# A change to a kernel

A Trainium2 kernel in raw Bass. Each change is traced through the code before it is run; then its result is given, and at the end why.

## The inputs

From the reference program:

~~~python
kernel_name = 'mk_decoder_postln_d1_seqx_r4_0f22d7'
~~~

The reference program's inputs, by name, type and shape:

~~~text
x: float32 [4, 512, 512]
ctx_2048: float32 [4, 512, 512]
L0_attn_conv_w: float32 [8192, 1, 4]
L0_attn_w_qkv: float32 [512, 8192]
L0_attn_w_z: float32 [512, 4096]
L0_attn_w_b: float32 [512, 32]
L0_attn_w_a: float32 [512, 32]
L0_attn_w_out: float32 [4096, 512]
L0_attn_dt_bias: float32 [32]
L0_attn_A_log: float32 [32]
L0_attn_norm_w: float32 [128]
L0_xattn_w: float32 [512]
L0_xattn_u: float32 [512]
L0_ffn_A: float32 [64, 16, 512]
L0_ffn_B: float32 [64, 512, 16]
L0_ffn_W: float32 [512, 512]
L0_ffn_bias: float32 [512]
~~~

## The kernel

This version passes the check below. Parts that the changes do not touch are left out, as marked.

~~~python
from contextlib import ExitStack
import numpy as np
import concourse.bass as bass
from concourse import mybir
F32 = mybir.dt.float32
F32R = mybir.dt.float32r
ALU = mybir.AluOpType
ACT = mybir.ActivationFunctionType
AXX = mybir.AxisListType.X
B, S, D = 4, 512, 512
HV, HK, DH = 32, 16, 128
HJ = HV // HK
C = 128
NC = S // C
KT = D // 128
TAPS = 4
NT = B * NC
NA, NR, TOPK = 64, 16, 4
AR = NA * NR
Q = 32
# ... lines 21 to 33 stand in the diff
    yst by_token stats2 rstd2 x2 turned2 x2T
    arrows sq vec n2 m8 i8 idx pick route chosen v zz
    biased zT_in zT base product sum stats3 rstd3 yn""".split()
def decoder_kernel(nc, a, out):
    with ExitStack() as ctx:
        t, names = {}, []
        def sb(scope, name, *shape, dtype=F32):
            full = f"{name}_{len(names)}"
            names.append(full)
            t[name] = scope.enter_context(nc.sbuf_tensor(full, list(shape), dtype))
            return t[name]
        def sems(scope, wanted):
            return {n: scope.enter_context(nc.semaphore(f"{n}_{len(names)}")) for n in wanted}
        dram = lambda name, shape: nc.dram_tensor(name, shape, F32, kind="Internal").ap()
        scratch = {"decay": dram("decay_scratch", (HV, B * S)), "ends": dram("ends_scratch", (HV, NT))}
        banks = [ctx.enter_context(nc.psum_tensor(f"bank{i}", [128, 512], F32)) for i in range(8)]
        sb(ctx, "acc", 128, B, NC, D)
# ... lines 51 to 57 stand in the diff
            with ExitStack() as prep:
                sb(prep, "wab", 128, KT, 2 * HV)
                sb(prep, "xT", 128, NC, KT, B, C)
                sb(prep, "stack", 2 * HV, B * S)
                for name in ("yrow", "ex", "wr", "lg"):
                    sb(prep, name, HV, B * S)
                for name in ("dt", "negA"):
                    sb(prep, name, HV, 1)
                sb(prep, "ends", HV, NT)
                setup(nc, a, t, banks, scratch, sems(prep, SETUP_SEMS))
# ... lines 68 to 81 stand in the diff
                             ("xn0", D), ("xn1", D), *((f"{n}{i}", S + 1) for n in "opq" for i in range(2)),
                             *((f"{n}{i}", S) for n in ("d1_", "d2_", "d3_", "d4_", "ev") for i in range(2)),
                             ("ffn_A", KT, AR), ("ffn_B", 8, D), ("ffn_W", KT, D), ("bias", D), ("iota", NA),
                             ("y0", D), ("y1", D), ("yst0", KT, C), ("yst1", KT, C),
                             *((f"x2_{i}", D) for i in range(NC)), *((f"x2T{i}", KT, C) for i in range(NC)),
                             ("z0", AR), ("z1", AR), ("zT", 8, C), ("vec0", AR), ("vec1", AR), ("n2", NA), ("m8", 8), ("idx", 8),
                             ("route", NA), ("v", NR), ("sn0", 16), ("sn1", 16), ("sm0", 16), ("sm1", 16)):
            sb(ctx, name, 128, *shape)
        sb(ctx, "i8", 128, 8, dtype=mybir.dt.uint32)
        tail(nc, a, t, banks, out, sems(ctx, TAIL_SEMS))
def setup(nc, a, t, banks, scratch, on):
    stack, yrow, ex, wr, lg, negA = (t[n] for n in ("stack", "yrow", "ex", "wr", "lg", "negA"))
    chunks = lambda r: r[:].rearrange("p (n c) -> p n c", c=C)
    def sync(sp):
        def load(dst, src, sem):
            sp.dma_start(dst, src).then_inc(on[sem], 16)
# ... lines 98 to 105 left out
        sp.wait_ge(on["others"], 1)
        sp.dma_start(scratch["decay"], ex[:]).then_inc(on["d_scratch"], 16)
        sp.wait_ge(on["ends"], 1)
        sp.dma_start(scratch["ends"], t["ends"][:]).then_inc(on["d_scratch"], 16)
        sp.wait_ge(on["d_in"], 64)
        sp.wait_ge(on["d_scratch"], 32)
# ... lines 112 to 115 left out
    def tensor(pe):
# ... lines 117 to 122 left out
        pe.wait_ge(on["betas"], B)
# ... lines 124 to 128 left out
    def scalar(act):
        for b in range(B):
# ... lines 131 to 133 left out
            act.activation(yrow[:, s], banks[b][0:HV, :], ACT.Identity, bias=t["dt"][:]).then_inc(on["yrow"], 1)
            act.activation(stack[HV:2 * HV, s], banks[b][HV:2 * HV, :], ACT.Sigmoid).then_inc(on["betas"], 1)
        act.wait_ge(on["yrow"], B)
        act.activation(ex[:], yrow[:], ACT.Abs).then_inc(on["exs"], 1)
        act.wait_ge(on["exs"], 1)
        act.activation(ex[:], ex[:], ACT.Exp, scale=-1.0).then_inc(on["exs"], 1)
# ... lines 140 to 143 left out
        act.activation(ex[:], yrow[:], ACT.Exp, scale=negA[:]).then_inc(on["exs"], 1)
        for h in range(2):
            act.wait_ge(on["tokens"], h + 1)
            act.activation(t["tok"][:, 2 * h:2 * h + 2, :, :].rearrange("p b c n -> p (b c n)"), banks[4 + h][:],
                           ACT.Copy).then_inc(on["tok_copied"], 1)
    def vector(dve):
# ... lines 150 to 153 left out
        dve.tensor_scalar(negA[:], negA[:], -1.0, None, ALU.mult).then_inc(on["gates"], 1)
# ... lines 155 to 165 left out
        dve.tensor_tensor(lg[:], lg[:], wr[:], ALU.mult).then_inc(on["gates"], 1)
        dve.wait_ge(on["gates"], 7)
        dve.tensor_tensor(lg[:], lg[:], ex[:], ALU.mult).then_inc(on["gates"], 1)
# ... lines 169 to 177 left out
        dve.tensor_tensor_scan(stack[0:HV, :], ex[:], wr[:], 0.0, ALU.mult, ALU.add).then_inc(on["cums"], 1)
        dve.wait_ge(on["cums"], 1)
        dve.tensor_copy(t["ends"][:].rearrange("p (c b) -> p b c", c=NC),
                        stack[0:HV, :].rearrange("p (b c s) -> p b c s", b=B, c=NC)[:, :, :, C - 1]).then_inc(on["ends"], 1)
# ... lines 182 to 187 left out
def attention(nc, a, t, banks, scratch, on):
    decay_rows = scratch["decay"].rearrange("(h j) (b c s) -> c h j b s", j=HJ, b=B, c=NC)
    ends_rows = scratch["ends"].rearrange("(h j) (c b) -> c h j b", j=HJ, b=B)
    tok = t["tok"][:].rearrange("p b c (k h j) -> p b c k h j", k=2, j=HJ)
    eye = t["eye4"][:, 0, :]
    by2 = lambda ap: ap.rearrange("p (b j) -> p b j", j=HJ)
    rows = lambda q: slice(Q * q, Q * q + Q)
# ... lines 195 to 207 stand in the diff
    def sync(sp):
        def fetch_w(h, k):
            if 4 * h + k >= 2:
                sp.wait_ge(on["w_lo"], 4 * h + k - 1)
            sp.dma_start(t["w_raw"][:, k % 2], a["w_proj"][h, :, k]).then_inc(on[f"d_w{k % 2}"], 16)
# ... lines 213 to 221 stand in the diff
                sp.dma_start(t["x_raw"][:].rearrange("p k b t -> p (k b t)"), a["x_chunks"][n % NC]).then_inc(on["d_x"], 16)
                if n % NC == 0:
                    fetch_w(n // NC, 0)
                    fetch_w(n // NC, 1)
            if 0 <= p < NS and p % NC == 0:
                if p:
                    sp.wait_ge(on["tap"], 12 * p)
                sp.dma_start(t["convw"][:], a["conv_w"][p // NC]).then_inc(on["d_conv"], 16)
            if 0 <= p < NS:
                if p:
                    sp.wait_ge(on["E"], 2 * p)
                sp.dma_start(t["decay"][:].rearrange("p j b s -> p j (b s)"),
# ... lines 234 to 245 stand in the diff
                if k == 0:
                    if s:
                        pe.wait_ge(on["xf"], s)
                    pe.wait_ge(on["silu"], 4 * s + 2)
                elif s:
                    pe.wait_ge(on["U_done"], s)
                for b in range(B):
                    mm = pe.transpose(solve_bank(k)[:, b * C:(b + 1) * C], two("kq", s)[:, b, k, :], eye)
# ... lines 254 to 270 left out
        def x_part(s, n):
            x8 = blocks8(solve_bank(0))
            pe.wait_ge(on["Tc"], 5 * s + n + 1)
# ... lines 274 to 282 left out
        def y_part(s, n):
            y8 = blocks8(solve_bank(1))
            pe.wait_ge(on["Xc"], 5 * s + n + 1)
            pe.wait_ge(on["Uc"], 5 * s + n + 1)
# ... lines 287 to 292 left out
        def join_a(s):
            x64 = by_unit(solve_bank(0))
            pe.wait_ge(on["T64"], s + 1)
            for u in range(8):
                mm = pe.matmul(x64[hi, u], lhsT=M8[lo, u, hi], rhs=T64[:, u, :], start=True, stop=True)
            mm.then_inc(on["XF"], 1)
        def join_b(s):
            u64, U = by_unit(solve_bank(1)), two("U", s)
            pe.wait_ge(on["xf"], s + 1)
            pe.wait_ge(on["Y4_read"], s + 1)
            for u in range(8):
                mm = pe.matmul(u64[lo, u], lhsT=xf[hi, u, :], rhs=U[hi, u, hi], start=True, stop=True)
            mm.then_inc(on["UF"], 1)
        def read(s):
            if s % NC == 0:
                return
            kq = two("kq", s)
            for half in range(2):
                pe.wait_ge(on["acc"], 4 * (s - 1) + half + 1)
                if half == 0:
# ... lines 313 to 319 stand in the diff
                mm.then_inc(on["KS"], 1)
            for half in range(2):
                pe.wait_ge(on["acc"], 4 * (s - 1) + half + 3)
                for i in range(2):
                    b = 2 * half + i
                    mm = pe.matmul(banks[6 + half][:, i * 256:(i + 1) * 256], lhsT=kq[:, b, 1, :], rhs=St[:, b], start=True, stop=True)
                mm.then_inc(on["QS"], 1)
        def delta(s):
            rhs, U = R if s % NC else two("Vn", s), two("U", s)
            for half in range(2):
                if s % NC:
                    pe.wait_ge(on["R"], 2 * later(s) + half + 1)
                else:
                    if s:
                        pe.wait_ge(on["acc"], 4 * (s - 1) + half + 1)
                    pe.wait_ge(on["Vn"], 2 * s + 2)
                pe.wait_ge(on["U_done"], s + 1)
                for i in range(4):
                    u = 4 * half + i
                    mm = pe.matmul(banks[4 + half][:, i * C:(i + 1) * C], lhsT=U[:, u, :], rhs=rhs[:, u // HJ, u % HJ], start=True, stop=True)
                mm.then_inc(on["TR"], 1)
        def output(s):
            P = two("P", s)
            for half in range(2):
                if s % NC:
                    pe.wait_ge(on["O_state"], 2 * later(s) + half + 1)
                elif s:
                    pe.wait_ge(on["acc"], 4 * (s - 1) + half + 3)
                pe.wait_ge(on["Dl"], 2 * s + half + 1)
                pe.wait_ge(on["P"], 2 * s + 2)
                for i in range(4):
                    b, j = divmod(4 * half + i, HJ)
# ... lines 352 to 360 stand in the diff
                mm.then_inc(on["SD"], 1)
        def turn(s):
            for j in range(HJ):
                pe.wait_ge(on["og"], 2 * s + j + 1)
                pe.wait_ge(on["on"], s + 1)
                for b in range(B):
                    mm = pe.transpose(banks[6 + j][:, b * C:(b + 1) * C], R[:, b, j], eye)
# ... lines 368 to 381 stand in the diff
                pe.wait_ge(on["y"], 4 * s + j - 1)
            elif s:
                pe.wait_ge(on["z_read"], 2 * (s - 1) + j + 1)
            if j == 0:
                pe.wait_ge(on["x_lo"], 4 * s + 4)
                pe.wait_ge(on["w_lo"], 4 * (s // NC) + 4)
            for i, (k, p, q) in enumerate(TERMS):
                mm = pe.matmul(banks[j % 2][:].rearrange("p (b t) -> p b t", b=B), lhsT=t[f"w_{p}"][:, k, j, :], rhs=t[f"x_{q}"][:, k],
                               start=i == 0, stop=i == len(TERMS) - 1)
            mm.then_inc(on["proj"], 1)
        def gate(s, b):
# ... lines 393 to 395 left out
            for n, (k, p, q) in enumerate(TERMS):
                mm = pe.matmul(banks[half][:, i * 256:(i + 1) * 256], lhsT=t[f"x_{p}"][:, k, b, :], rhs=t[f"w_{q}"][:, k, 4:6, :],
                               start=n == 0, stop=n == len(TERMS) - 1)
            if i == 1:
                mm.then_inc(on["z"], 1)
        for r in range(-2, NS):
            state, solve, ahead = r >= 0, 0 <= r + 1 < NS, r + 2 < NS
# ... lines 403 to 452 left out
            if solve:
                y_part(r + 1, 4)
            if state:
                out(r, 0)
            if solve:
                join_a(r + 1)
            if state:
                out(r, 1)
                out(r, 2)
            if solve:
                join_b(r + 1)
            if state:
                out(r, 3)
    def scalar(act):
        def lengths_kq(s):
            K = two("K", s)
            for k in range(2):
# ... lines 470 to 483 stand in the diff
                act.wait_ge(on["v_turned"], 2 * s + j + 1)
                act.wait_ge(on["nk"], s + 1)
                if s >= 2:
                    act.wait_ge(on["TR"], 2 * (s - 2) + 2)
                for b in range(B):
                    op = act.activation(two("Vn", s)[:, b, j], solve_bank(j)[:, b * C:(b + 1) * C], ACT.Copy, scale=nk(s)[:, b:b + 1])
                op.then_inc(on["Vn"], 1)
        def join_a(s):
# ... lines 492 to 494 left out
            act.activation(xf[hi].rearrange("p u s -> p (u s)"), solve_bank(0)[hi, :], ACT.Copy, scale=-1.0).then_inc(on["xf"], 1)
        def join_b(s):
            act.wait_ge(on["UF"], s + 1)
            act.activation(two("U", s)[lo, :, hi], by_unit(solve_bank(1))[lo], ACT.Copy).then_inc(on["U_done"], 1)
        def read(s):
            if s % NC == 0:
                return
            for half in range(2):
                act.wait_ge(on["QS"], 2 * later(s) + half + 1)
                act.wait_ge(on["cum"], s + 1)
                act.wait_ge(on["on"], s)
                for i in range(4):
                    u = 4 * half + i
                    op = act.activation(O[:, u // HJ, u % HJ], banks[6 + half][:, i * C:(i + 1) * C], ACT.Copy, scale=cum(s)[:, u:u + 1])
                op.then_inc(on["O_state"], 1)
        def delta(s):
            for half in range(2):
                act.wait_ge(on["TR"], 2 * s + half + 1)
# ... lines 513 to 519 stand in the diff
                op.then_inc(on["Dl"], 1)
        def update(s):
# ... lines 522 to 535 stand in the diff
                op = act.activation(De[:, u // HJ, u % HJ], O[:, u // HJ, u % HJ], ACT.Square, accum_out=t["ss"][:, u:u + 1])
            op.then_inc(on["ss"], 1)
        def normed(s):
            act.wait_ge(on["ron"], s + 1)
            act.wait_ge(on["TR"], 2 * s + 2)
            if s:
                act.wait_ge(on["on_turned"], 2 * s)
            for u in range(8):
                op = act.activation(R[:, u // HJ, u % HJ], O[:, u // HJ, u % HJ], ACT.Copy, scale=t["ron"][:, u:u + 1])
            op.then_inc(on["on"], 1)
        def turn(s):
            for j in range(HJ):
# ... lines 548 to 554 stand in the diff
            act.wait_ge(on["proj"], 4 * s + j + 1)
            act.wait_ge(on["halo"], 4 * s + j + 1)
            act.activation(xb[:, :, TAPS - 1:], bank[:].rearrange("p (b t) -> p b t", b=B), ACT.Copy).then_inc(on["xb"], 1)
            act.wait_ge(on["d_conv"], 16 * (s // NC + 1))
            if 4 * s + j >= 2:
                act.wait_ge(on["silu"], 4 * s + j - 1)
            act.activation(y, bank[:], ACT.Copy, scale=t["convw"][:, j, TAPS - 1:]).then_inc(on["y"], 1)
        def silu(s, j):
            kq, y3 = two("kq", s), t["conv"][:, j % 2].rearrange("p (b t) -> p b t", b=B)
            act.wait_ge(on["tap"], 12 * s + 3 * j + 3)
            if j < 2:
                if s >= 2:
                    act.wait_ge(on["gram"], 2 * (s - 2) + 2)
                    if (s - 2) % NC:
                        act.wait_ge(on["QS"], 2 * (later(s - 2) + 1))
# ... lines 570 to 575 left out
        def gate(s, half):
            act.wait_ge(on["z"], 2 * s + half + 1)
            if s >= 2:
                act.wait_ge(on["og"], 2 * (s - 2) + 2)
            act.activation(two("sz", s)[:, 2 * half:2 * half + 2].rearrange("p b j d -> p (b j d)"), banks[half][:],
                           ACT.Silu).then_inc(on["z_read"], 1)
        def split(s, k):
            if s:
                act.wait_ge(on["z"], 2 * s)
            if s % NC == 0:
                act.wait_ge(on[f"d_w{k % 2}"], 16 * (2 * (s // NC) + k // 2 + 1))
                act.activation(t["w_hi"][:, k], t["w_raw"][:, k % 2], ACT.Copy).then_inc(on["w_hi"], 1)
            act.wait_ge(on["d_x"], 16 * (s + 1))
            act.activation(t["x_hi"][:, k], t["x_raw"][:, k], ACT.Copy).then_inc(on["x_hi"], 1)
        for r in range(-3, NS):
            state, solve, ahead, fresh = r >= 0, 0 <= r + 1 < NS, 0 <= r + 2 < NS, r + 3 < NS
            if solve:
                lengths_kq(r + 1)
            if state:
                read(r)
            if ahead:
                project(r + 2, 0)
            if state:
                delta(r)
            if solve:
                by_token(r + 1)
            if ahead:
# ... lines 603 to 608 stand in the diff
                lengths(r)
            if ahead:
                project(r + 2, 2)
                silu(r + 2, 1)
                project(r + 2, 3)
# ... lines 614 to 619 stand in the diff
            if state:
                turn(r)
            if ahead:
                gate(r + 2, 1)
            if fresh:
                split(r + 3, 0)
            if solve:
                join_a(r + 1)
            if fresh:
                split(r + 3, 1)
                split(r + 3, 2)
            if solve:
                join_b(r + 1)
            if fresh:
                split(r + 3, 3)
    def vector(dve):
        def decays(s):
            dve.wait_ge(on["d_decay"], 16 * (s + 1))
            for j in range(HJ):
                dve.tensor_tensor_scan(t["E"][:, j].rearrange("p b s -> p (b s)"), t["decay"][:, j].rearrange("p b s -> p (b s)"),
                                       t["eye4"][:].rearrange("p b s -> p (b s)"), 0.0, ALU.mult, ALU.add).then_inc(on["E"], 1)
            for j in range(HJ):
                dve.wait_ge(on["E"], 2 * s + j + 1)
                dve.tensor_copy(by2(last(s))[:, :, j], t["E"][:, j, :, C - 1]).then_inc(on["last"], 1)
        def read(s):
            if s % NC == 0:
                return
            for half in range(2):
                dve.wait_ge(on["KS"], 2 * later(s) + half + 1)
                dve.wait_ge(on["Vn"], 2 * s + 2)
                dve.wait_ge(on["ncum"], s + 1)
                dve.wait_ge(on["on_turned"], 2 * s)
# ... lines 652 to 655 left out
                op.then_inc(on["R"], 1)
        def gram(s):
            h, c = divmod(s, NC)
            dve.wait_ge(on["squares"], 2 * s + 2)
            if s >= 2:
                dve.wait_ge(on["ron"], s - 1)
                dve.wait_ge(on["Vn"], 2 * (s - 2) + 2)
            dve.tensor_scalar(n2(s), t["sums"][:], EPS_NORM, None, ALU.add).then_inc(on["n2"], 1)
            dve.wait_ge(on["n2"], s + 1)
            dve.reciprocal(r2(s), n2(s)).then_inc(on["r2"], 1)
            dve.tensor_copy(by2(cum(s)), tok[:, :, c, 0, h]).then_inc(on["cum"], 1)
            dve.wait_ge(on["r2"], s + 1)
            dve.tensor_tensor(by2(cf(s)), tok[:, :, c, 1, h], r2(s)[:, 0:4].unsqueeze(2).broadcast_to([128, B, HJ]), ALU.mult).then_inc(on["cf"], 1)
            dve.wait_ge(on["cum"], s + 1)
            dve.tensor_scalar(ncum(s), cum(s), -1.0, None, ALU.mult).then_inc(on["ncum"], 1)
            dve.tensor_scalar(by2(wq(s)), r2(s)[:, 4:8].unsqueeze(2).broadcast_to([128, B, HJ]), 1.0 / DH, None, ALU.mult).then_inc(on["wq"], 1)
            for half in range(2):
# ... lines 673 to 682 left out
                        op = dve.scalar_tensor_tensor(out=t["M"][:, b, j], in0=b4[:, i, 0], scalar=cf(s)[:, 2 * b + j:2 * b + j + 1],
                                                      in1=t["E"][:, j, b], op0=ALU.mult, op1=ALU.mult)
                op.then_inc(on["M"], 1)
                if half == 0 and s >= 2:
                    dve.wait_ge(on["PD"], 2 * (s - 2) + 2)
# ... lines 688 to 690 left out
        def blocks(s):
            dve.wait_ge(on["M"], 2 * s + 2)
# ... lines 693 to 696 left out
            dve.tensor_tensor(Tc[:], Tc[:], level(0), ALU.mult).then_inc(on["Nc"], 1)
            dve.wait_ge(on["Nc"], 2 * s + 2)
            dve.tensor_tensor(Tc[:], Tc[:], level(5), ALU.add).then_inc(on["Tc"], 1)
        def x_part(s, n):
            x8 = blocks8(solve_bank(0))
            dve.wait_ge(on["Tc"], 5 * s + n + 1)
            dve.transpose(Uc[:], Tc[:]).then_inc(on["Uc"], 1)
# ... lines 704 to 709 left out
            op.then_inc(on["Xc"], 1)
        def y_part(s, n):
            y8, U = blocks8(solve_bank(1)), two("U", s)
            if n < 4:
                dve.wait_ge(on["Y"], 5 * s + n + 1)
                dve.wait_ge(on["Uc"], 5 * s + n + 1)
                dve.tensor_tensor(Tc[:], Tc[:], y8, ALU.add).then_inc(on["Tc"], 1)
                return
            dve.wait_ge(on["Tc"], 5 * s + 5)
# ... lines 719 to 723 left out
            dve.tensor_copy(T64[Q:2 * Q, :, 0:Q], y8[Q:2 * Q]).then_inc(on["T64"], 1)
            dve.wait_ge(on["Uc"], 5 * s + 5)
            if s >= 2:
                dve.wait_ge(on["TR"], 2 * (s - 2) + 2)
            for q in range(4):
                dve.tensor_copy(U[rows(q), :, rows(q)], Uc[rows(q)])
# ... lines 730 to 732 left out
        def output(s):
            for half in range(2):
                o2 = O[:, 2 * half:2 * half + 2].rearrange("p b j d -> p (b j d)")
                z2 = two("sz", s)[:, 2 * half:2 * half + 2].rearrange("p b j d -> p (b j d)")
                bank = banks[6 + half]
                dve.wait_ge(on["PD"], 2 * s + half + 1)
                if s % NC:
                    dve.wait_ge(on["O_state"], 2 * later(s) + half + 1)
                    dve.tensor_tensor(o2, bank[:], o2, ALU.add).then_inc(on["O_sum"], 1)
                    dve.wait_ge(on["O_sum"], 2 * later(s) + half + 1)
                    dve.wait_ge(on["z_read"], 2 * s + 2)
                    dve.tensor_tensor(o2, o2, z2, ALU.mult).then_inc(on["og"], 1)
                else:
                    dve.wait_ge(on["z_read"], 2 * s + 2)
                    if s:
# ... lines 748 to 757 stand in the diff
                    b, j = divmod(4 * half + i, HJ)
                    op = dve.scalar_tensor_tensor(out=St[:, b, j], in0=St[:, b, j], scalar=two("ends", s)[:, j, b:b + 1],
                                                  in1=banks[4 + half][:, i * C:(i + 1) * C], op0=ALU.mult, op1=ALU.add)
                op.then_inc(on["S_next"], 1)
        def factors(s):
            f = t["f"]
            dve.wait_ge(on["ss"], s + 1)
            dve.wait_ge(on["wq"], s + 1)
            if s:
                dve.wait_ge(on["ron"], s)
            dve.tensor_tensor(f[:], t["ss"][:], wq(s), ALU.mult).then_inc(on["f"], 1)
            dve.wait_ge(on["f"], 4 * s + 1)
            dve.tensor_scalar(f[:], f[:], 1.0 / DH, EPS_NORM, ALU.mult, ALU.add).then_inc(on["f"], 1)
            dve.wait_ge(on["f"], 4 * s + 2)
            dve.reciprocal(f[:], f[:]).then_inc(on["f"], 1)
            dve.wait_ge(on["f"], 4 * s + 3)
            dve.tensor_tensor(f[:], f[:], wq(s), ALU.mult).then_inc(on["f"], 1)
# ... lines 775 to 780 stand in the diff
                n = 12 * s + 3 * j + i
                if i == 0:
                    dve.wait_ge(on["y"], 4 * s + j + 1)
                else:
                    dve.wait_ge(on["tap"], n)
                dve.scalar_tensor_tensor(out=y3, in0=xb[:, :, i:i + C], scalar=t["convw"][:, j, i:i + 1], in1=y3,
                                         op0=ALU.mult, op1=ALU.add).then_inc(on["tap"], 1)
        def split(s, k):
            if s % NC == 0:
                dve.wait_ge(on["w_hi"], 4 * (s // NC) + k + 1)
                dve.tensor_tensor(t["w_lo"][:, k], t["w_raw"][:, k % 2], t["w_hi"][:, k], ALU.subtract).then_inc(on["w_lo"], 1)
        for r in range(-3, NS):
            state, solve, ahead, fresh = r >= 0, 0 <= r + 1 < NS, 0 <= r + 2 < NS, r + 3 < NS
            if solve:
                decays(r + 1)
            if state:
                read(r)
            if solve:
# ... lines 799 to 807 left out
            if solve:
# ... lines 809 to 811 left out
            if solve:
# ... lines 813 to 815 left out
            if state:
                factors(r)
            if solve:
                x_part(r + 1, 2)
            if ahead:
                taps(r + 2, 2)
            if solve:
                y_part(r + 1, 2)
                x_part(r + 1, 3)
            if ahead:
# ... lines 826 to 831 stand in the diff
            if solve:
                y_part(r + 1, 4)
            if state:
                out(r, 0)
            if fresh:
                split(r + 3, 1)
            if state:
                out(r, 1)
            if fresh:
                split(r + 3, 2)
            if state:
                out(r, 2)
                out(r, 3)
            if fresh:
                split(r + 3, 3)
    def gpsimd(pool):
        def gram(s):
            pool.wait_ge(on["n2"], s + 1)
            if s >= 2:
# ... lines 851 to 856 stand in the diff
                if s:
                    pool.wait_ge(on["ss"], s)
                for i in range(4):
# ... lines 860 to 865 stand in the diff
                pool.wait_ge(on["on"], s)
            pool.tensor_tensor(t["ron"][:], t["f"][:], t["half"][:], ALU.pow).then_inc(on["ron"], 1)
        def project(s, j):
            xb, halo, n = t["xb"][:, j % 2], t["halo"][:, j], 4 * s + j
            if n >= 2:
                pool.wait_ge(on["tap"], 3 * (n - 2) + 3)
                pool.wait_ge(on["save"], n - 1)
            if s % NC == 0:
                pool.memset(xb[:, :, 0:TAPS - 1], 0.0).then_inc(on["halo"], 1)
            else:
                pool.wait_ge(on["save"], n - 3)
                pool.tensor_copy(xb[:, :, 0:TAPS - 1], halo).then_inc(on["halo"], 1)
            pool.wait_ge(on["xb"], n + 1)
            pool.wait_ge(on["halo"], n + 1)
            pool.tensor_copy(halo, xb[:, :, C:C + TAPS - 1]).then_inc(on["save"], 1)
        def split(s, k):
            pool.wait_ge(on["x_hi"], 4 * s + k + 1)
            pool.tensor_tensor(t["x_lo"][:, k], t["x_raw"][:, k], t["x_hi"][:, k], ALU.subtract).then_inc(on["x_lo"], 1)
        for r in range(-3, NS):
            state, solve, ahead, fresh = r >= 0, 0 <= r + 1 < NS, 0 <= r + 2 < NS, r + 3 < NS
            if solve:
                gram(r + 1)
            if ahead:
                project(r + 2, 0)
            if state:
                delta(r)
            if ahead:
                project(r + 2, 1)
# ... lines 894 to 900 stand in the diff
    with nc.Block() as block:
        block.sync(sync)
        block.gpsimd(gpsimd)
        block.scalar(scalar)
        block.vector(vector)
        block.tensor(tensor)
def tail(nc, a, t, banks, out, on):
# ... lines 908 to 911 left out
    prev, now = slice(0, S), slice(1, S + 1)
# ... lines 913 to 915 left out
    x1 = lambda i: t["x1T"][:, i % KT, i // KT, :]
    cols = lambda i: t["x1T"][:, :, i // NC, (i % NC) * C:(i % NC + 1) * C]
    wkv_w = lambda i: t["wkv_w"][:, i % KT:i % KT + 1]
    wkv_u = lambda i: t["wkv_u"][:, i % KT:i % KT + 1]
    def sync(sp):
        def fetch(i):
            if i >= KT:
                sp.wait_ge(on["Ev"], i - KT + 1)
            sp.dma_start(t["ctx"][:, i % KT, :], ctxT[:, i % KT, i // KT, :]).then_inc(on[f"d_ctx{i % KT}"], 16)
        for name in ("wkv_w", "wkv_u"):
            sp.dma_start(t[name][:], a[name]).then_inc(on["d_wkv"], 16)
        fetch(0)
        fetch(1)
        sp.dma_start(t["ffn_A"][:], a["ffn_A"].rearrange("(k p) n -> p k n", p=128)).then_inc(on["d_ffn"], 16)
        sp.dma_start(t["ffn_B"][:], a["ffn_B"].rearrange("(k p) n -> p k n", p=128)).then_inc(on["d_ffn"], 16)
        sp.dma_start(t["ffn_W"][:], a["ffn_W"].rearrange("(k p) n -> p k n", p=128)).then_inc(on["d_ffn"], 16)
        sp.dma_start(t["bias"][:], a["ffn_bias"].partition_broadcast(128)).then_inc(on["d_ffn"], 16)
        sp.dma_start(t["iota"][:], a["iota"]).then_inc(on["d_ffn"], 16)
        for r in range(-6, NT):
            if r + 8 < NT:
                fetch(r + 8)
            if r >= 0:
                sp.wait_ge(on["yn"], r + 1)
                sp.dma_start(by_out[:, r // NC, r % NC, :], two("y", r)[:]).then_inc(on[f"d_out{r % 2}"], 16)
        sp.wait_ge(on["d_out0"], 16 * NT // 2)
        sp.wait_ge(on["d_out1"], 16 * NT // 2)
    def tensor(pe):
        def norm1(i):
            bank = banks[i % NC]
# ... lines 945 to 1009 left out
    def scalar(act):
        def norm1(i):
            act.wait_ge(on["turned1"], i + 1)
            act.activation(cols(i), banks[i % NC][:].rearrange("p (k s) -> p k s", k=KT), ACT.Copy).then_inc(on["x1T"], 1)
# ... lines 1014 to 1020 left out
        def sums(i):
            act.wait_ge(on["d4"], i + 1)
            act.activation(two("d4_", i)[:], two("d4_", i)[:], ACT.Exp).then_inc(on["E"], 1)
        def by_token(i):
            act.wait_ge(on["yk"], KT * (i // NC) + KT)
            if i >= 2:
                act.wait_ge(on["by_token"], i - 1)
            act.activation(two("yst", i)[:], cols(i), ACT.Copy).then_inc(on["yst"], 1)
        def norm2(i):
# ... lines 1030 to 1032 left out
            act.activation(four("x2T", i)[:].rearrange("p k s -> p (k s)"), banks[2][:], ACT.Copy).then_inc(on["x2T"], 1)
        def squares(i):
            for h in range(2):
# ... lines 1036 to 1039 left out
                act.activation(two("z", i)[:, s], banks[3 + h][:], ACT.Square).then_inc(on["sq"], 1)
                if i >= 2:
                    act.wait_ge(on["v"], i - 1)
                act.activation(two("vec", i)[:, s], banks[3 + h][:], ACT.Copy).then_inc(on["vec"], 1)
        def turn_z(i, h):
# ... lines 1045 to 1047 left out
            act.activation(t["zT"][:, 4 * h:4 * h + 4].rearrange("p k s -> p (k s)"), banks[5][:], ACT.Copy).then_inc(on["zT"], 1)
# ... lines 1049 to 1065 left out
    def vector(dve):
        def stats1(i):
# ... lines 1068 to 1070 left out
            dve.bn_stats(st[:, 2:8], t["acc"][:, i // NC, i % NC, :]).then_inc(on["stats1"], 1)
# ... lines 1072 to 1075 left out
        def norm1(i):
# ... lines 1077 to 1080 left out
            dve.tensor_scalar(two("xn", i)[:], t["acc"][:, i // NC, i % NC, :], st[:, 0:1], st[:, 9:10], ALU.subtract,
                              ALU.mult).then_inc(on["xn1"], 1)
        def maxima(i):
# ... lines 1084 to 1087 left out
            dve.tensor_tensor_scan(o[:, now], wkv_w(i).broadcast_to([128, S]), x1(i), OLD, ALU.add, ALU.max).then_inc(on["o"], 1)
# ... lines 1089 to 1092 left out
            dve.tensor_tensor(two("d1_", i)[:], o[:, prev], o[:, now], ALU.subtract).then_inc(on["d1"], 1)
# ... lines 1094 to 1097 left out
        def sums(i):
            d4 = two("d4_", i)
            dve.wait_ge(on["d3"], i + 1)
            dve.scalar_tensor_tensor(out=d4[:], in0=x1(i), scalar=wkv_u(i), in1=d4[:], op0=ALU.add, op1=ALU.subtract).then_inc(on["d4"], 1)
            dve.wait_ge(on["A2"], i + 1)
            dve.wait_ge(on["E2"], i + 1)
            dve.tensor_tensor_scan(two("q", i)[:, now], two("d1_", i)[:], two("d2_", i)[:], 0.0, ALU.mult, ALU.add).then_inc(on["q"], 1)
        def quotient(i):
# ... lines 1106 to 1109 left out
            dve.tensor_tensor_scan(two("p", i)[:, now], two("d1_", i)[:], two("ev", i)[:], 0.0, ALU.mult, ALU.add).then_inc(on["p"], 1)
            dve.wait_ge(on["q"], i + 1)
            dve.wait_ge(on["A"], i + 1)
            dve.tensor_tensor(d2[:], two("d3_", i)[:], two("q", i)[:, prev], ALU.mult).then_inc(on["Aq"], 1)
# ... lines 1114 to 1118 left out
        def finish(i):
            dve.wait_ge(on["rden"], i + 1)
            dve.wait_ge(on["num"], i + 1)
            dve.tensor_tensor(two("d2_", i)[:], two("d2_", i)[:], two("ev", i)[:], ALU.mult).then_inc(on["y"], 1)
# ... lines 1123 to 1132 left out
        def norm2(i):
# ... lines 1134 to 1138 left out
            dve.tensor_scalar(four("x2_", i)[:], banks[1][:], sn[:, 0:1], sn[:, 9:10], ALU.subtract, ALU.mult).then_inc(on["x2"], 1)
        def choose(i):
# ... lines 1141 to 1157 left out
            dve.tensor_scalar(t["route"][:], t["route"][:], 1.0 / TOPK, None, ALU.mult).then_inc(on["route"], 1)
        def spread(i):
# ... lines 1160 to 1163 left out
            dve.tensor_tensor(arrow(vec[:]), arrow(vec[:]), wide, ALU.mult).then_inc(on["chosen"], 1)
# ... lines 1165 to 1167 left out
            dve.tensor_tensor(arrow(z[:]), wide, t["v"][:].unsqueeze(1).broadcast_to([128, NA, NR]), ALU.mult).then_inc(on["zz"], 1)
        def store(i):
# ... lines 1170 to 1182 left out
            dve.tensor_scalar(y[:], y[:], sm[:, 0:1], sm[:, 9:10], ALU.subtract, ALU.mult).then_inc(on["yn"], 1)
# ... lines 1184 to 1212 left out
    def gpsimd(pool):
# ... lines 1214 to 1217 left out
        def maxima(i):
# ... lines 1219 to 1222 left out
            pool.tensor_tensor(two("d2_", i)[:], x1(i), two("o", i)[:, now], ALU.subtract).then_inc(on["d2"], 1)
# ... lines 1224 to 1226 left out
            pool.tensor_tensor(two("d3_", i)[:], two("o", i)[:, prev], two("d4_", i)[:], ALU.subtract).then_inc(on["d3"], 1)
        def sums(i):
            pool.wait_ge(on["E2"], i + 1)
            pool.wait_ge(on[f"d_ctx{i % KT}"], 16 * (i // KT + 1))
            if i >= 2:
                pool.wait_ge(on["y"], i - 1)
            pool.tensor_tensor(two("ev", i)[:], two("d2_", i)[:], t["ctx"][:, i % KT, :], ALU.mult).then_inc(on["ev"], 1)
        def quotient(i):
# ... lines 1235 to 1238 left out
            pool.tensor_tensor(d1[:], two("d3_", i)[:], two("p", i)[:, prev], ALU.mult).then_inc(on["Ap"], 1)
            pool.wait_ge(on["E"], i + 1)
            pool.tensor_tensor(ev[:], two("d4_", i)[:], t["ctx"][:, i % KT, :], ALU.mult).then_inc(on["Ev"], 1)
# ... lines 1242 to 1291 left out
def kernel(x, ctx_2048, L0_attn_conv_w, L0_attn_w_qkv, L0_attn_w_z, L0_attn_w_b, L0_attn_w_a, L0_attn_w_out,
# ... lines 1293 to 1306 left out
    row, col = np.arange(128)[:, None] % Q, np.arange(Q)[None, :]
    level = np.stack([-((row // (2 * m) == col // (2 * m)) & (row % (2 * m) >= m) & (col % (2 * m) < m)).astype(np.float32)
# ... lines 1309 to 1330 left out
~~~

## The check

Each version is built for the chip and then run in the instruction-level simulator with its race detector on. The run must end, and the outputs must be finite and agree with the reference within bounds. A version can fail by a data race, a semaphore race, a deadlock, NaN or inf, wrong values, a read of memory that it has not written, or a refusal by the build. The simulator fills memory that was never written with NaN and refuses most reads of bytes that still belong to an earlier tile.

## Change 1, to the kernel above

~~~diff
--- before.py
+++ after.py
@@ -21,13 +21,15 @@
 NS = HK * NC
 EPS_NORM, EPS_LN = 1e-6, 1e-5
 OLD = -1e38
-TERMS = [(k, a, b) for k in range(KT) for a, b in (("hi", "hi"), ("hi", "lo"), ("lo", "hi"))]
+PAIRS = (("hi", "hi"), ("hi", "lo"), ("lo", "hi"))
+TERMS = [(k, a, b) for k in range(KT) for a, b in PAIRS]
+OUT_TERMS = [(j, a, b) for j in range(HJ) for a, b in PAIRS]
 SETUP_SEMS = "d_first d_in d_scratch ones zeroed ab yrow exs w_plus ln gates cums others ends betas tokens tok_copied".split()
 ATTENTION_SEMS = """d_x d_w0 d_w1 d_conv d_decay d_ends d_wout
     w_hi w_lo x_hi x_lo proj halo xb y save tap silu z z_read
     E last kq_turned K_read squares n2 r2 nk cum cf ncum wq gram M P v_turned Vn
     Nc Tc Uc X Xc Y T64 U_diag Y4_read XF xf UF U_done
-    KS R QS O_state TR Dl De PD O_sum og SD S_first S_next ss f ron on on_turned onT out_proj acc""".split()
+    KS R QS O_state TR Dl De PD O_sum og SD S_first S_next ss f ron on on_turned onT_hi onT_lo wout_hi wout_lo out_proj acc""".split()
 TAIL_SEMS = """d_wkv d_ffn d_ctx0 d_ctx1 d_ctx2 d_ctx3 d_out0 d_out1 fills
     stats1 rstd1 xn1 turned1 x1T
     o d1 A2 d2 E2 m d3 A d4 E ev q p Ap Ev num Aq den rden y yk
@@ -51,7 +53,7 @@
         sb(ctx, "eye4", 128, 4, 128)
         sb(ctx, "half", 128, 8)
         with ExitStack() as attn:
-            for name, *shape in (("level", 6, Q), ("tok", B, NC, 2 * HV), ("normw", 1), ("convw", 4, TAPS), ("wout", HJ, D),
+            for name, *shape in (("level", 6, Q), ("tok", B, NC, 2 * HV), ("normw", 1), ("convw", 4, TAPS), ("wout_raw", D),
                                  ("U0", 8, 128), ("U1", 8, 128)):
                 sb(attn, name, 128, *shape)
             sb(attn, "T64", 64, 8, 64)
@@ -68,14 +70,15 @@
             for name, *shape in (("kq0", B, 2, C), ("kq1", B, 2, C), ("vT", HJ, B, C), ("sz0", B, HJ, DH), ("sz1", B, HJ, DH),
                                  ("xb", 2, B, C + TAPS - 1), ("conv", 2, B * C), ("halo", 4, B, TAPS - 1),
                                  ("x_raw", KT, B, C), ("w_raw", 2, 6, 128), ("decay", HJ, B, C), ("E", HJ, B, C),
-                                 ("M", B, HJ, C), ("P0", B, HJ, C), ("P1", B, HJ, C), ("sums", 8), ("junk", 8, C), ("small0", 64),
+                                 ("M", B, HJ, C), ("P0", B, HJ, C), ("P1", B, HJ, C), ("sums", 8), ("small0", 64),
                                  ("small1", 64), ("K0", B, DH), ("K1", B, DH), ("Vn0", B, HJ, DH), ("Vn1", B, HJ, DH),
                                  ("ends0", HJ, B), ("ends1", HJ, B),
                                  ("Tc", 8, Q), ("Uc", 8, Q), ("Xc", 8, Q), ("xf", 8, 64), ("S", B, HJ, DH), ("R", B, HJ, DH),
-                                 ("Dl", B, HJ, DH), ("De", B, HJ, DH), ("O", B, HJ, DH), ("onT", HJ, B, C),
+                                 ("Dl", B, HJ, DH), ("De", B, HJ, DH), ("O", B, HJ, DH),
                                  ("ss", 8), ("f", 8), ("ron", 8)):
                 sb(attn, name, 128, *shape)
-            for name, *shape in (("x_hi", KT, B, C), ("x_lo", KT, B, C), ("w_hi", KT, 6, 128), ("w_lo", KT, 6, 128)):
+            for name, *shape in (("x_hi", KT, B, C), ("x_lo", KT, B, C), ("w_hi", KT, 6, 128), ("w_lo", KT, 6, 128),
+                                 ("wout_hi", HJ, D), ("wout_lo", HJ, D), ("onT_hi", HJ, B, C), ("onT_lo", HJ, B, C)):
                 sb(attn, name, 128, *shape, dtype=F32R)
             attention(nc, a, t, banks, scratch, sems(attn, ATTENTION_SEMS))
         for name, *shape in (("x1T", KT, B, S), ("ctx", KT, S), ("wkv_w", KT), ("wkv_u", KT), ("mhalf", 8), ("stats0", 16), ("stats1", 16),
@@ -195,13 +198,16 @@
     lo, hi = slice(0, 64), slice(64, 128)
     level = lambda n: t["level"][:, n].unsqueeze(1).broadcast_to([128, 8, Q])
     M8 = t["M"][:].rearrange("p b j s -> p (b j) s")
-    Tc, Uc, Xc, T64, xf, St, R, Dl, De, O, onT = (t[n] for n in ("Tc", "Uc", "Xc", "T64", "xf", "S", "R", "Dl", "De", "O", "onT"))
+    Tc, Uc, Xc, T64, xf, St, R, Dl, De, O = (t[n] for n in ("Tc", "Uc", "Xc", "T64", "xf", "S", "R", "Dl", "De", "O"))
     small = lambda s: t[f"small{s % 2}"]
     of = lambda s, n, w=8: small(s)[:, n:n + w]
     n2, r2, nk = (lambda s: of(s, 0)), (lambda s: of(s, 8)), (lambda s: of(s, 16, 4))
     cf, cum, ncum, wq, last = (lambda s: of(s, 24)), (lambda s: of(s, 32)), (lambda s: of(s, 40)), (lambda s: of(s, 48)), (lambda s: of(s, 56))
     two = lambda name, s: t[f"{name}{s % 2}"]
     later = lambda s: 3 * (s // NC) + s % NC - 1
+    grows = lambda s: s % NC < NC - 1
+    grown = lambda s: 3 * (s // NC) + min(s % NC, 3)
+    scaled = lambda s: 2 * (s // NC) + min(max(s % NC - 1, 0), 2)
     solve_bank = lambda n: banks[2 + n % 2]
     blocks8 = lambda bank: bank[:, 0:256].rearrange("p (u s) -> p u s", u=8)
     by_unit = lambda bank: bank[:].rearrange("p (u s) -> p u s", u=8)
@@ -213,9 +219,10 @@
         for r in range(-3, NS):
             s, p, n, i = r + 1, r + 2, r + 3, r
             if 0 <= i and i % NC == 0:
-                if i:
-                    sp.wait_ge(on["out_proj"], 4 * i)
-                sp.dma_start(t["wout"][:], a["w_out"][i // NC]).then_inc(on["d_wout"], 16)
+                for j in range(HJ):
+                    if i + j:
+                        sp.wait_ge(on["wout_lo"], HJ * (i // NC) + j)
+                    sp.dma_start(t["wout_raw"][:], a["w_out"][i // NC, :, j]).then_inc(on["d_wout"], 16)
             if n < NS:
                 if n:
                     sp.wait_ge(on["x_lo"], 4 * n)
@@ -234,12 +241,13 @@
                              decay_rows[p % NC, p // NC].partition_broadcast(128)).then_inc(on["d_decay"], 16)
                 if p >= 2:
                     sp.wait_ge(on["S_first"], 2 * ((p - 2) // NC + 1))
-                    if later(p - 2) + 1 > 0:
-                        sp.wait_ge(on["S_next"], 2 * (later(p - 2) + 1))
+                    if scaled(p - 1):
+                        sp.wait_ge(on["S_next"], 2 * scaled(p - 1))
                 sp.dma_start(two("ends", p)[:], ends_rows[p % NC, p // NC].partition_broadcast(128)).then_inc(on["d_ends"], 16)
             if n < NS and n % NC == 0:
                 fetch_w(n // NC, 2)
                 fetch_w(n // NC, 3)
+        sp.wait_ge(on["d_ends"], 16 * NS)
     def tensor(pe):
         def turn_kq(s):
             for k in range(2):
@@ -313,7 +321,7 @@
                     pe.wait_ge(on["silu"], 4 * s + 2)
                     pe.wait_ge(on["S_first"], 2 * (s // NC + 1))
                     if s % NC > 1:
-                        pe.wait_ge(on["S_next"], 2 * (later(s - 1) + 1))
+                        pe.wait_ge(on["S_next"], 2 * scaled(s))
                 for i in range(2):
                     b = 2 * half + i
                     mm = pe.matmul(banks[4 + half][:, i * 256:(i + 1) * 256], lhsT=kq[:, b, 0, :], rhs=St[:, b], start=True, stop=True)
@@ -352,9 +360,11 @@
                     mm = pe.matmul(banks[6 + half][:, i * C:(i + 1) * C], lhsT=P[:, b, j], rhs=Dl[:, b, j], start=True, stop=True)
                 mm.then_inc(on["PD"], 1)
         def update(s):
+            if not grows(s):
+                return
             for half in range(2):
-                pe.wait_ge(on["De"], 2 * s + half + 1)
-                pe.wait_ge(on["K_read"], s + 1)
+                pe.wait_ge(on["De"], 2 * grown(s) + half + 1)
+                pe.wait_ge(on["K_read"], grown(s) + 1)
                 for i in range(2):
                     b = 2 * half + i
                     mm = pe.matmul(banks[4 + half][:, i * 256:(i + 1) * 256], lhsT=two("K", s)[:, b], rhs=De[:, b], start=True, stop=True)
@@ -368,14 +378,17 @@
                 mm.then_inc(on["on_turned"], 1)
         def out(s, b):
             if b < 2:
-                if s % NC:
-                    pe.wait_ge(on["S_next"], 2 * later(s) + b + 1)
+                if s % NC == 0:
+                    pe.wait_ge(on["S_first"], 2 * (s // NC) + b + 1)
+                elif grows(s):
+                    pe.wait_ge(on["S_next"], 2 * scaled(s) + b + 1)
                 else:
-                    pe.wait_ge(on["S_first"], 2 * (s // NC) + b + 1)
-            pe.wait_ge(on["onT"], 2 * s + 2)
-            pe.wait_ge(on["d_wout"], 16 * (s // NC + 1))
-            for j in range(HJ):
-                mm = pe.matmul(banks[4 + b][:], lhsT=onT[:, j, b, :], rhs=t["wout"][:, j, :], start=j == 0, stop=j == 1)
+                    pe.wait_ge(on["Dl"], 2 * s + b + 1)
+            pe.wait_ge(on["onT_lo"], 2 * s + 2)
+            pe.wait_ge(on["wout_lo"], HJ * (s // NC + 1))
+            for i, (j, p, q) in enumerate(OUT_TERMS):
+                mm = pe.matmul(banks[4 + b][:], lhsT=t[f"onT_{p}"][:, j, b, :], rhs=t[f"wout_{q}"][:, j, :], start=i == 0,
+                               stop=i == len(OUT_TERMS) - 1)
             mm.then_inc(on["out_proj"], 1)
         def project(s, j):
             if j >= 2:
@@ -470,14 +483,16 @@
                 bank = solve_bank(k)
                 act.wait_ge(on["kq_turned"], 2 * s + k + 1)
                 if k == 0:
-                    if s >= 2:
-                        act.wait_ge(on["SD"], 2 * (s - 2) + 2)
-                    act.activation(K[:].rearrange("p b d -> p (b d)"), bank[:], ACT.Copy).then_inc(on["K_read"], 1)
+                    if grows(s):
+                        if s >= 2 and grown(s - 1):
+                            act.wait_ge(on["SD"], 2 * grown(s - 1))
+                        act.activation(K[:].rearrange("p b d -> p (b d)"), bank[:], ACT.Copy).then_inc(on["K_read"], 1)
                     if s:
                         act.wait_ge(on["n2"], s)
+                    act.wait_ge(on["K_read"], grown(s + 1))
                 for b in range(B):
-                    n = 4 * k + b
-                    op = act.activation(t["junk"][:, n], bank[:, b * C:(b + 1) * C], ACT.Square, accum_out=t["sums"][:, n:n + 1])
+                    n, row = 4 * k + b, bank[:, b * C:(b + 1) * C]
+                    op = act.activation(row, row, ACT.Square, accum_out=t["sums"][:, n:n + 1])
                 op.then_inc(on["squares"], 1)
         def by_token(s):
             for j in range(HJ):
@@ -513,7 +528,7 @@
                 act.wait_ge(on["cf"], s + 1)
                 if s:
                     act.wait_ge(on["PD"], 2 * s)
-                    act.wait_ge(on["De"], 2 * s)
+                    act.wait_ge(on["De"], 2 * grown(s))
                 for i in range(4):
                     u = 4 * half + i
                     op = act.activation(Dl[:, u // HJ, u % HJ], banks[4 + half][:, i * C:(i + 1) * C], ACT.Copy, scale=cf(s)[:, u:u + 1])
@@ -522,14 +537,14 @@
             if s % NC:
                 return
             for half in range(2):
-                act.wait_ge(on["SD"], 2 * s + half + 1)
+                act.wait_ge(on["SD"], 2 * grown(s) + half + 1)
                 if s:
                     act.wait_ge(on["QS"], 2 * (later(s - 1) + 1))
                 act.activation(St[:, 2 * half:2 * half + 2].rearrange("p b j d -> p (b j d)"), banks[4 + half][:],
                                ACT.Copy).then_inc(on["S_first"], 1)
         def lengths(s):
             act.wait_ge(on["og"], 2 * s + 2)
-            act.wait_ge(on["SD"], 2 * s + 2)
+            act.wait_ge(on["SD"], 2 * grown(s + 1))
             if s:
                 act.wait_ge(on["f"], 4 * (s - 1) + 1)
             for u in range(8):
@@ -548,7 +563,13 @@
                 act.wait_ge(on["on_turned"], 2 * s + j + 1)
                 if s:
                     act.wait_ge(on["out_proj"], 4 * s)
-                act.activation(onT[:, j].rearrange("p b s -> p (b s)"), banks[6 + j][:], ACT.Copy, scale=t["normw"][:]).then_inc(on["onT"], 1)
+                act.activation(t["onT_hi"][:, j].rearrange("p b s -> p (b s)"), banks[6 + j][:], ACT.Copy,
+                               scale=t["normw"][:]).then_inc(on["onT_hi"], 1)
+        def split_wout(h, j):
+            if h:
+                act.wait_ge(on["out_proj"], 4 * NC * h)
+            act.wait_ge(on["d_wout"], 16 * (HJ * h + j + 1))
+            act.activation(t["wout_hi"][:, j], t["wout_raw"][:], ACT.Copy).then_inc(on["wout_hi"], 1)
         def project(s, j):
             bank = banks[j % 2]
             xb, y = t["xb"][:, j % 2], t["conv"][:, j % 2]
@@ -603,6 +624,8 @@
                 project(r + 2, 1)
             if state:
                 update(r)
+                if r % NC == 0:
+                    split_wout(r // NC, 0)
             if ahead:
                 silu(r + 2, 0)
             if state:
@@ -614,6 +637,8 @@
                 silu(r + 2, 2)
             if state:
                 normed(r)
+                if r % NC == 0:
+                    split_wout(r // NC, 1)
             if ahead:
                 gate(r + 2, 0)
                 silu(r + 2, 3)
@@ -748,10 +773,10 @@
                         dve.wait_ge(on["on"], s)
                     dve.tensor_tensor(o2, bank[:], z2, ALU.mult).then_inc(on["og"], 1)
         def update(s):
-            if s % NC == 0:
+            if s % NC == 0 or not grows(s):
                 return
             for half in range(2):
-                dve.wait_ge(on["SD"], 2 * s + half + 1)
+                dve.wait_ge(on["SD"], 2 * grown(s) + half + 1)
                 dve.wait_ge(on["QS"], 2 * (later(s) + 1))
                 dve.wait_ge(on["d_ends"], 16 * (s + 1))
                 for i in range(4):
@@ -775,6 +800,14 @@
         def out(s, b):
             dve.wait_ge(on["out_proj"], 4 * s + b + 1)
             dve.tensor_tensor(t["acc"][:, b, s % NC, :], banks[4 + b][:], t["acc"][:, b, s % NC, :], ALU.add).then_inc(on["acc"], 1)
+        def turn(s):
+            for j in range(HJ):
+                hi_j, lo_j = (t[name][:, j].rearrange("p b s -> p (b s)") for name in ("onT_hi", "onT_lo"))
+                dve.wait_ge(on["onT_hi"], 2 * s + j + 1)
+                if s:
+                    dve.wait_ge(on["out_proj"], 4 * s)
+                dve.scalar_tensor_tensor(out=lo_j, in0=banks[6 + j][:], scalar=t["normw"][:], in1=hi_j.bitcast(F32), op0=ALU.mult,
+                                         op1=ALU.subtract).then_inc(on["onT_lo"], 1)
         def taps(s, j):
             xb, y3 = t["xb"][:, j % 2], t["conv"][:, j % 2].rearrange("p (b t) -> p b t", b=B)
             for i in range(TAPS - 1):
@@ -826,6 +859,9 @@
                 taps(r + 2, 3)
             if solve:
                 y_part(r + 1, 3)
+            if state:
+                turn(r)
+            if solve:
                 x_part(r + 1, 4)
             if fresh:
                 split(r + 3, 0)
@@ -851,6 +887,8 @@
                 pool.wait_ge(on["Vn"], 2 * (s - 2) + 2)
             pool.tensor_tensor(nk(s), n2(s)[:, 0:4], t["half"][:, 0:4], ALU.pow).then_inc(on["nk"], 1)
         def delta(s):
+            if not grows(s):
+                return
             for half in range(2):
                 pool.wait_ge(on["Dl"], 2 * s + half + 1)
                 pool.wait_ge(on["last"], 2 * s + 2)
@@ -860,6 +898,11 @@
                     u = 4 * half + i
                     op = pool.tensor_scalar(De[:, u // HJ, u % HJ], Dl[:, u // HJ, u % HJ], last(s)[:, u:u + 1], None, ALU.mult)
                 op.then_inc(on["De"], 1)
+        def split_wout(h, j):
+            if h:
+                pool.wait_ge(on["out_proj"], 4 * NC * h)
+            pool.wait_ge(on["wout_hi"], HJ * h + j + 1)
+            pool.tensor_tensor(t["wout_lo"][:, j], t["wout_raw"][:], t["wout_hi"][:, j], ALU.subtract).then_inc(on["wout_lo"], 1)
         def factors(s):
             pool.wait_ge(on["f"], 4 * s + 4)
             if s:
@@ -894,7 +937,11 @@
                 project(r + 2, 2)
                 project(r + 2, 3)
             if state:
+                if r % NC == 0:
+                    split_wout(r // NC, 0)
                 factors(r)
+                if r % NC == 0:
+                    split_wout(r // NC, 1)
             if fresh:
                 for k in range(KT):
                     split(r + 3, k)
~~~

### Trace

1. Hunks in order.
 - Constants: `PAIRS`, `OUT_TERMS`; semaphore `onT` becomes `onT_hi`, `onT_lo`, `wout_hi`, `wout_lo`.
 - SBUF: `wout` becomes `wout_raw` (one j); `junk` and `onT` go; four F32R tiles come.
 - Helpers `grows`, `grown`, `scaled`.
 - Sync: w_out is loaded per j; the `S_next` guard on `ends` is recounted; a final `d_ends` wait is added.
 - PE: `read`, `update` and `out` use the new counts; `out` becomes six F32R matmuls.
 - ACT: `K` is copied only when `grows`; Square writes its own PSUM row; `De`/`SD` counts change; `turn` writes `onT_hi`; `split_wout` is new.
 - DVE: `update` skips s%4==3; new `turn` writes `onT_lo` before `x_part(r+1, 4)`.
 - Pool: `delta` skips s%4==3; `split_wout` is new.

2. Counts. `grown(s)` for s=0..5 is 0,1,2,3,3,4, the growing chunks before s; `scaled(s)` is 0,0,1,2,2,2, the DVE state updates before s. SD gains 2 per growing chunk and S_next 2 at s%4 in {1,2}. PE `update(4)` waits De 7 and 8 and K_read 4; those are chunk 4's increments. `update(62)`: grown=47, De 95/96, K_read 48, again the last ones made. The skip conditions on PE, pool and DVE agree, so no counter comes up short in the printed lines.

3. State reads. PE `read(2)` waits S_next 2 and `read(3)` waits 4, the updates of chunks 1 and 2. `S_first` at s=4 waits SD 7/8 and QS 6, so chunk 3's reads of `St` are finished. The state after chunk 3 is discarded by that overwrite, so skipping its update loses no value.

4. Banks 4/5 at s=3. With no update there, is ACT still reading TR when `out` writes? `pe.wait_ge(on["Dl"], 2 * s + b + 1)` waits for the ACT copy out of bank 4+b. Growing chunks wait S_first or S_next, the readers of the update. Closed.

5. `K` slots. At s=4 ACT waits SD 2*grown(3)=6, covering the matmul of chunk 2 on the same slot. At s=5, SD 6 as well; chunk 3 never used K1, and chunk 1's use lies below 6. Closed.

6. In-place Square. Could it overwrite the bank before the K copy has read it? `act.wait_ge(on["K_read"], grown(s + 1))` closes that; at s=3 it asks for 3, already reached, and nothing copies. For k=1 no K copy reads the bank. Each element is written where it was read, fp32 into PSUM, which the Trainium skill allows ScalarE. PE waits on these banks stand partly in omitted lines; `squares` still marks completion of the operation that holds both accesses.

7. `De`. Pool `delta` writes after ss s; `lengths(s-1)` had waited SD 2*grown(s), which includes chunk s-1's update. `lengths(3)` waits SD 6, then f 9, which follows ss of chunk 2. Its scratch writes are therefore ordered after the earlier ones. ACT `delta` waits De 2*grown(s), all pool reads of older `Dl`; for chunk 3 there is no pool read, and PD covers PE. Closed.

8. `ends`. DMA p writes slot p%2, last read by `update(p-2)`; S_next 2*scaled(p-1) covers it: p=4 gives 4, p=5 gives 4 with chunk 3 reading nothing. Chunk 3's DMA has no completion wait before DMA 5 writes the same slot: does that race? Both are issued on the sync queue, and the skill says that one queue does not order DMA writes. The unchanged chunks 0 and 2 share `ends0` in the same manner: chunk 0's data is not waited for on `d_ends` before DMA 2, and that version passes. So the check has accepted this very shape of same-queue overwrite with unread data. The later wait for s=5 is 96, the full sum through DMA 5, though DMA 6 may be outstanding; chunk 1's wait of 32 beside DMA 2 has that shape too. A residual risk stays. The final wait 16*64 covers chunk 63's load before its memory goes to `tail`.

9. w_out order. Sync at r=0: DMA j=0, then `wout_lo` 1 before j=1. Does this block sync in a cycle? ACT reaches `split_wout(0, 0)` after `update(0)`, and pool's after `project(2, 3)`. These need x chunk 2, decay 1 and conv head 0, all issued at r≤-1. Pool j=0 gives wout_lo 1, sync loads j=1, ACT after `normed(0)` waits d_wout 32, and pool after `factors(0)` gives 2. `normed` needs ron from `factors`, which precedes pool's second split. At r=4: conv head 1 came at r=2, decay 5 and x 6 at r=3. No cycle shows. The last head (r=60) waits wout_lo 30, then 31, on the same path.
 Raw reuse waits wout_lo, whose pool read follows wout_hi, so both readers are done. hi/lo overwrites wait out_proj 16h. One d_wout DMA is in flight at a time.

10. `onT`. ACT writes hi after out_proj 4s; DVE waits onT_hi, reads bank 6+j and hi, writes lo. PE waits onT_lo 2s+2, hence both readers are off banks 6/7 before `out(s, 2)` writes. ACT on bank 7 beside DVE on bank 6 is no collision. The DVE operation has one PSUM tensor, one SBUF tensor and a [128,1] scalar, which is legal. Pool's subtraction is all SBUF and matches `x_lo` in form.

11. DVE `turn` placement. Could it stall ACT `turn`? ACT earlier needs ron and taps(r+2,3), both issued on DVE before it. PE `turn` precedes PE `y_part(r+1, 4)`, whose Xc/Uc come after DVE `turn`. PE `x_part(4)` shows a Tc 5s+5 wait, supplied by DVE `y_part(3)` beforehand. The middle of the PE round is left out; no printed line makes a cycle.

12. Space, bytes per partition. acc, eye4, half: 34848. Early attention tiles: 15172. F32 list: 102368. F32R: x 16384, w 24576, wout 8192, onT 8192, together 57344. Sum 209732 against about 208 KiB: about 3260 left, enough for small padding. `prep` is released before these tiles.

13. Shapes and values. `a["w_out"][h, :, j]` is [128, 512], as the former [128, HJ, D] load implies. `OUT_TERMS` has six entries, start at 0, stop at 5, in one 512-column bank. The dropped lo·lo term is tiny, as in `TERMS`.

14. Forecast. The riskiest new access is DVE's read of banks 6/7 and of `onT_hi`; `pe.wait_ge(on["onT_lo"], 2 * s + 2)` closes it. The unobserved `ends` loads and the narrow space margin leave doubt, but no certain fault emerges. A pass is expected.

Verdict before the run: it passes the check (chance of passing: 77 in 100).

### Result

The version passed the check. It also gave the right result on a Trainium2 chip.

## Why change 1 passed

A near version failed with a data race:

~~~text
RaceCondition: Single-core race (core 0)
WRITE(ffn_A_90) without proper synchronization with prior op WRITE(ends1_44) that updates d_ends_65 to 1024, but this WRITE only waited on d_ends_65 >= 1008. Both are SDMA packets (numbered per (queue, engine) ring, over the whole run, in the order their producers registered them): prior is packets on HWDGE queue of SP (qSPDynamicHW) engines 0,1,2,3,4,5,6,7,8,9,10,11,12,13,14,15 (#313 on engine 0); current is packets on HWDGE queue of SP (qSPDynamicHW) engines 0,1,2,3,4,5,6,7,8,9,10,11,12,13,14,15 (#318 on engine 0): same ring (engine 0), but no packet from #313 up to (not including) #318 carr [cut]
[cut]
~~~

From that version to this one:

~~~diff
--- before.py
+++ after.py
@@ -248,4 +248,5 @@
                 fetch_w(n // NC, 2)
                 fetch_w(n // NC, 3)
+        sp.wait_ge(on["d_ends"], 16 * NS)
     def tensor(pe):
         def turn_kq(s):
~~~

The easiest place to break was the last `ends` load. Before the change, DVE `update` ran at s=63 and executed `dve.wait_ge(on["d_ends"], 16 * (s + 1))`, which is 1024. The new `if s % NC == 0 or not grows(s): return` skips it, so the largest remaining wait in `update` is at s=62: 16*63 = 1008.

The load for p=63 goes into `ends1` and nobody reads it. The attention tiles are then released and `tail` allocates over them. The near version's message shows the result: `WRITE(ffn_A_90)` against `WRITE(ends1_44)`, with only 1008 of 1024 waited. The printed line that differs, `sp.wait_ge(on["d_ends"], 16 * NS)`, waits for 1024 on the sync queue before the attention block ends.

The deciding rule comes from the DMA skill page: two DMA writes on one queue are not ordered, only the full completion count is. The message agrees, finding no covering packet between #313 and #318.

Earlier unread loads are likely covered in another way. Before DMA 5 reuses `ends1`, sync waits E 10, so decay load 4, issued after ends load 3, has completed. Its strongly ordered increments land after earlier writes of the same engines.

The trace in hindsight. The forecast was right. Step 8 decided it: the final wait of 16*64 = 1024 covers chunk 63's load before `tail` takes its memory. It did not say that the skipped `update(63)` had held that wait before. Two steps hold a false detail. Step 12 leaves out `T64`, which takes 8*64*4 = 2048 bytes on every partition although it spans only 64; the sum is 211780 and about 1,000 bytes are left, not 3260. Step 11 says that `ron` is issued on DVE, but `pool.tensor_tensor(t["ron"][:], ...)` makes it on the pool engine, from the `f` that DVE `factors` issues before DVE `turn`; its conclusion stands.

Step 8 accepted the reuse of `ends` by DMA 5 because the older kernel passed with that shape, not by an ordering chain. Step 11 rested partly on the left-out middle of the PE round, and step 6 on omitted PE waits. The pass settles that the tiles of step 12 fit, the absence of a deadlock on the path of step 9, and the doubt over `ends` as far as the checker goes.

To carry over. When a change skips the consumer of a DMA load that is still issued, find which wait the consumer carried, and check that something still waits for the last load's full count before its bytes are reused.
